# A change to a kernel

A Trainium2 kernel in raw Bass. Each change is traced through the code before it is run; then its result is given, and at the end why.

## The inputs

From the reference program:

~~~python
kernel_name = 'mk_vit_tower_d1_tok_img512_r4_b901d8'
~~~

The reference program's inputs, by name, type and shape:

~~~text
x: float32 [4, 3, 224, 224]
L0_tok_W: float32 [128, 48]
L0_tok_b: float32 [128]
L0_tok_cls: float32 [1, 1, 128]
L0_attn_Wq: float32 [128, 128]
L0_attn_bq: float32 [128]
L0_attn_Wk: float32 [128, 128]
L0_attn_bk: float32 [128]
L0_attn_Wv: float32 [128, 128]
L0_attn_bv: float32 [128]
L0_attn_Wa: float32 [1, 128]
L0_attn_ba: float32 [1]
L0_attn_Wb: float32 [1, 128]
L0_attn_bb: float32 [1]
L0_attn_cwq: float32 [128, 1, 4]
L0_attn_cbq: float32 [128]
L0_attn_cwk: float32 [128, 1, 4]
L0_attn_cbk: float32 [128]
L0_attn_cwv: float32 [128, 1, 4]
L0_attn_cbv: float32 [128]
L0_attn_norm_w: float32 [128]
L0_attn_Wg: float32 [128, 128]
L0_attn_bg: float32 [128]
L0_attn_Wo: float32 [128, 128]
L0_attn_bo: float32 [128]
L0_ffn_gfc1_w: float32 [128, 128]
L0_ffn_gfc1_b: float32 [128]
L0_ffn_gfc2_w: float32 [8, 128]
L0_ffn_gfc2_b: float32 [8]
L0_ffn_W1: float32 [512, 128]
L0_ffn_b1: float32 [512]
L0_ffn_W2: float32 [128, 512]
L0_ffn_b2: float32 [128]
L0_ffn_ln_g: float32 [128]
L0_ffn_ln_b: float32 [128]
L0_ffn_tv_W1: float32 [8, 512, 128]
L0_ffn_tv_b1: float32 [8, 512]
L0_ffn_tv_W2: float32 [8, 128, 512]
L0_ffn_tv_b2: float32 [8, 128]
L0_ffn_tv_ln_g: float32 [8, 128]
L0_ffn_tv_ln_b: float32 [8, 128]
~~~

## The kernel

This version passes the check below. Parts that the changes do not touch are left out, as marked.

~~~python
import concourse.bass as bass
# ... lines 2 to 8 stand in the diff
NB = 4
IMG, PATCH = 224, 4
GRID = IMG // PATCH
TOK = GRID * GRID + 1
D = 128
C = 128
STEPS = -(-TOK // C)
LAST = TOK - C * (STEPS - 1)
PIX = 3 * PATCH * PATCH
KX = PIX + 3
TAPS = 4
HIST = TAPS - 1
LEVELS = 7
EPS = 1e-5
F = 512
FB = F // D
NE = 8
LN_MERGE = 0.03
GROUP = 4
GROUPS = STEPS // GROUP
UNITS = GROUPS + 1
def need(engine, semaphore, value):
    if not isinstance(value, int) or value > 0:
        engine.wait_ge(semaphore, value)
def apart(engine):
    engine.nop(nofuse=True)
def vit_tower(nc, x, tok_WT, tok_b, tok_cls, WqT, bq, WkT, bk, WvT, bv, WaT, ba, WbT, bb, cwqT, cbq, cwkT, cbk,
              cwvT, cbv, norm_w, WgT, bg, WoT, bo, gfc1_wT, gfc1_b, gfc2_wT, gfc2_b, W1, b1, W2, b2, ln_g, ln_b,
              tv_W1, tv_b1, tv_W2, tv_b2, tv_ln_g, tv_ln_b, out):
    ctx = ExitStack()
    with ctx:
        def sb(name, shape, dt=F32):
            return ctx.enter_context(nc.sbuf_tensor(name, shape, dt))
        def sem(name):
# ... lines 43 to 49 stand in the diff
        mask_1 = sb("mask_1", [D, KX])
        ones = sb("ones", [D, D])
        half_neg = sb("half_neg", [D, 4])
        half_pos = sb("half_pos", [D, 4])
        euler = sb("euler", [D, 8])
        We = sb("We", [D, D])
        SA = sb("SA", [D, 516])
        SB = sb("SB", [D, 512])
        Wo_T = sb("Wo_T", [D, D])
        gfc1_T = sb("gfc1_T", [D, D])
        gfc1_bc = sb("gfc1_bc", [D, 1])
        bo_rows = sb("bo_rows", [D, D])
        h1buf = sb("h1buf", [D, NB, STEPS, C])
        xc = h1buf[0:KX, :, :, :].rearrange("p b s c -> p b (s c)")
        ln2 = sb("ln2", [D, STEPS, NB, 2])
        work = sb("work", [D, 25420])
        offset = [0]
        def tile(n, *shape):
            at = offset[0]
            offset[0] += n
            t = work[:, at:at + n]
            if len(shape) == 2:
                return t.rearrange("p (a c) -> p a c", a=shape[0])
            if len(shape) == 3:
                return t.rearrange("p (a b c) -> p a b c", a=shape[0], b=shape[1])
            return t
        xt = [tile(NB * C, NB, C) for _ in range(2)]
# ... lines 77 to 82 stand in the diff
        qT = [tile(NB * D, NB, D) for _ in range(2)]
        decay = tile(NB * C, NB, C)
        cdecay = tile(NB * C, NB, C)
        Bm = [tile(NB * C, NB, C) for _ in range(2)]
# ... lines 87 to 92 stand in the diff
        pairs = tile(NB * 64, NB, 64)
        Y = [tile(NB * C, NB, C) for _ in range(2)]
        X = [tile(NB * C, NB, C) for _ in range(2)]
        state = tile(NB * D, NB, D)
# ... lines 97 to 135 left out
        bank = [ctx.enter_context(nc.psum_tensor(f"bank{i}", [D, 512], F32)) for i in range(8)]
        blk_ps, X_ps, small_ps = bank[0], bank[2], bank[7]
        def by4(t):
            return t[:, :].rearrange("p (b c) -> p b c", b=NB)
        def by32(t):
# ... lines 141 to 148 stand in the diff
        wsum = pro[:, 1794:1795]
        WcT = pro[:, 1920:1920 + D]
        rhs_all = pro[:, 2048:2048 + 516]
        fold = pro[:, 2580:2580 + 516]
        bias_row = pro[0:1, 3100:3100 + 516]
        cb_row = pro[0:1, 3620:3620 + 512]
        onehot2 = pro[0:1, 4140:4140 + D]
        onehot1 = pro[0:1, 4268:4268 + D]
        cwT = pro[0:TAPS, 4410:4410 + 384]
        selA = pro[0:TAPS, 4800:4800 + D]
        selB = pro[0:TAPS, 4930:4930 + D]
        nw_col = pro[:, 5060:5061]
        cwA = pro[:, 5100:5100 + 384]
        cwB = pro[:, 5500:5500 + 384]
# ... lines 163 to 170 stand in the diff
        We_zero = sem("We_zero")
        ones_set = sem("ones_set")
# ... lines 173 to 260 left out
        def half(t, b, k, second):
            m = 1 << k
            if b is None:
                return t.rearrange("p b (n h m) -> p b n h m", h=2, m=m)[:, :, :, second, :]
            return t[:, b, :].rearrange("p (n h m) -> p n h m", h=2, m=m)[:, :, second, :]
        def on(j, lag):
            return not isinstance(j, int) or 0 <= j + lag < STEPS
# ... lines 268 to 291 stand in the diff
            (bias_row[:, 0:128], row1(bk)), (bias_row[:, 128:256], row1(bv)), (bias_row[:, 256:384], row1(bg)),
            (bias_row[:, 384:512], row1(bq)), (bias_row[:, 512:513], row1(ba)), (bias_row[:, 513:514], row1(bb)),
            (cb_row[:, 0:128], row1(cbk)), (cb_row[:, 128:256], row1(cbv)), (cb_row[:, 256:384], row1(cbq)),
            (cwT[:, 0:128], cwkT[:, :]), (cwT[:, 128:256], cwvT[:, :]), (cwT[:, 256:384], cwqT[:, :]),
            (nw_col, col1(norm_w)), (gfc1_bc[:, :], col1(gfc1_b)), (bo_rows[:, :], bo.partition_broadcast(D)),
        ]
        W_IN = 16 * len(weights_early)
        ffn = make_ffn(nc, ctx, sb, sem, work, locals())
# ... lines 300 to 314 stand in the diff
                    if on(j, LF):
                        s = j + LF
# ... lines 317 to 328 left out
                if on(j, LC):
# ... lines 330 to 333 left out
                    nc.scalar.copy(X[p], ident4[:, :, :]).then_inc(X_reset, 1)
# ... lines 335 to 384 left out
                if on(j, LH):
# ... lines 386 to 388 left out
                    nc.scalar.activation(relu_h, by4(bank[5]), ACT.Relu, bias=gfc1_bc[:, 0:1]).then_inc(relu_ready, 1)
                if on(j, LI):
                    s = j + LI
                    act.wait_ge(Xps_done, 6 * s + 6)
                    nc.scalar.copy(X[par][0:64, :, 64:128], by64(X_ps)[0:64]).then_inc(X6_ready, 1)
# ... lines 394 to 398 left out
                if on(j, LE):
                    s = j + LE
                    act.wait_ge(hist_ready, s + 1)
# ... lines 402 to 408 stand in the diff
            nc.gpsimd.memset(ones[:, :], 1.0).then_inc(ones_set, 1)
            nc.gpsimd.memset(masks[:, :, :], 1.0).then_inc(ones_set, 1)
# ... lines 411 to 414 left out
            nc.gpsimd.affine_select(out=ident[:, :], in_=ones[:, :], pattern=[[-1, D]], compare_op=ALU.is_equal,
                                    fill=0.0, base=0, channel_multiplier=1).then_inc(con, 1)
            pool.wait_ge(con, 1)
            nc.gpsimd.affine_select(out=ident0[:, :], in_=ident[:, :], pattern=[[1, D]], compare_op=ALU.is_gt,
# ... lines 419 to 425 stand in the diff
                                    fill=0.0, base=-(PIX + 1), channel_multiplier=0)
            sel = ((selA, 3, 2), (selB, 1, 0))
            for t, low, high in sel:
                nc.gpsimd.affine_select(out=t[:, 0:64], in_=ones[0:TAPS, 0:64], pattern=[[0, 64]],
                                        compare_op=ALU.is_equal, fill=0.0, base=-low, channel_multiplier=1)
                nc.gpsimd.affine_select(out=t[:, 64:128], in_=ones[0:TAPS, 0:64], pattern=[[0, 64]],
                                        compare_op=ALU.is_equal, fill=0.0, base=-high, channel_multiplier=1)
            nc.gpsimd.affine_select(out=onehot2.rearrange("p (h c) -> p h c", h=2), in_=ones[0:1, :].rearrange("p (h c) -> p h c", h=2),
# ... lines 434 to 464 stand in the diff
                    nc.gpsimd.tensor_copy(xt[par][0:KX, :, :], xc[:, :, bass.ds(s * C, C)]).then_inc(xt_ready, 1)
                if on(j, LE):
                    s = j + LE
                    if not isinstance(s, int) or s > 0:
# ... lines 469 to 472 left out
                        nc.gpsimd.tensor_copy(xs[par][0:KX, :, 0:HIST], xs[p][0:KX, :, C:XW]).then_inc(hist_ready, 1)
                    else:
                        nc.gpsimd.memset(xs[par][0:KX, :, 0:HIST], 0.0).then_inc(hist_ready, 1)
                if on(j, LH):
# ... lines 477 to 480 left out
                    nc.gpsimd.tensor_scalar(var2e[:, :], mv2[:, :, 1], EPS, None, ALU.add).then_inc(var2e_ready, 1)
# ... lines 482 to 484 left out
                if on(j, LE):
# ... lines 486 to 489 left out
                    nc.gpsimd.tensor_scalar(var1e[:, :], mv1[:, :, 1], EPS, None, ALU.add).then_inc(var1e_ready, 1)
# ... lines 491 to 495 left out
                    nc.gpsimd.tensor_tensor(rmat, mask_x[:, :].unsqueeze(1).broadcast_to([D, NB, KX]),
                                            rstd1[:, :].unsqueeze(2).broadcast_to([D, NB, KX]), ALU.mult).then_inc(rmask_done, 1)
                    pool.wait_ge(rmask_done, s + 1)
                    nc.gpsimd.tensor_tensor(rmat, rmat, mask_1[:, :].unsqueeze(1).broadcast_to([D, NB, KX]),
                                            ALU.add).then_inc(rmat_ready, 1)
                if on(j, LF):
# ... lines 502 to 507 left out
                    nc.gpsimd.tensor_tensor(sq_q, qT[p], qT[p], ALU.mult).then_inc(sqq_ready, 1)
# ... lines 509 to 516 left out
                if on(j, LF):
# ... lines 518 to 522 left out
                    nc.gpsimd.tensor_tensor(cdecay, decay, cneg[:, :].unsqueeze(2).broadcast_to([D, NB, C]),
                                            ALU.mult).then_inc(cdecay_ready, 1)
                if on(j, LH):
# ... lines 526 to 528 left out
                    n = LAST if isinstance(s, int) and s == STEPS - 1 else C
                    nc.gpsimd.tensor_tensor(gate_sum[:, :, 0:n], gate_sum[:, :, 0:n], relu_h[:, :, 0:n],
                                            ALU.add).then_inc(gate_summed, 1)
# ... lines 532 to 537 left out
                if on(j, LE):
                    s = j + LE
                    pool.wait_ge(h0_kept, s + 1)
                    h = h1buf[:, :, bass.ds(s, 1), :].rearrange("p b s c -> p b (s c)")
# ... lines 542 to 548 stand in the diff
            done = [0]
            def step_done(ins):
                done[0] += 1
                ins.then_inc(pro_dve, 1)
# ... lines 553 to 595 stand in the diff
                    if not on(j, LI):
                        return
# ... lines 598 to 606 left out
                    else:
                        m = 1 << k
                        nc.vector.tensor_tensor(half(newblk[k], None, k, 0), by64(blk_ps).rearrange("p b (n m) -> p b n m", m=m),
                                                masks[:, k, :].unsqueeze(1).broadcast_to([D, NB, 64]).rearrange("p b (n m) -> p b n m", m=m),
                                                ALU.mult).then_inc(blk_ready, 1)
                def grow(k):
# ... lines 613 to 617 left out
                    nc.vector.tensor_tensor(x, by64(X_ps).rearrange("p b (n m) -> p b n m", m=1 << k), x, ALU.add).then_inc(X_ready, 1)
                    dve.wait_ge(X_ready, 5 * s + k + 1)
                    nc.vector.transpose(Y[par].rearrange("p b c -> p (b c)"), X[par].rearrange("p b c -> p (b c)")).then_inc(Y_ready, 1)
                new_blocks(1)
                if on(j, LH):
# ... lines 623 to 626 left out
                    nc.vector.tensor_tensor(h, by4(bank[6]), h, ALU.add).then_inc(h1_ready, 1)
# ... lines 628 to 684 left out
                if on(j, LF):
# ... lines 686 to 688 left out
                    nc.vector.tensor_scalar(expo1[:, :], expo[:, :], 1.0, None, ALU.add).then_inc(expo1_ready, 1)
# ... lines 690 to 694 left out
                if on(j, LC):
# ... lines 696 to 700 left out
                    nc.vector.tensor_tensor(o, by4(bank[6]), QMs, ALU.add).then_inc(o_ready, 1)
                new_blocks(5)
                if on(j, LF):
# ... lines 704 to 706 left out
                    nc.vector.tensor_reduce(vsum[:, :], kvg[p][:, :, D:2 * D], AX.X, ALU.add).then_inc(vsum_ready, 1)
# ... lines 708 to 713 left out
                    nc.vector.tensor_scalar(vmean[:, :], vsum[:, :], 1.0 / D, None, ALU.mult).then_inc(vmean_ready, 1)
# ... lines 715 to 718 left out
                    nc.vector.scalar_tensor_tensor(cneg[:, :], rk2[:, :], -1.0, ab[:, 4:8], ALU.mult, ALU.mult).then_inc(cneg_ready, 1)
                if on(j, LF):
# ... lines 721 to 725 left out
                    nc.vector.tensor_tensor_scan(decay.rearrange("p b c -> p (b c)"), bank[4][:, :],
                                                 ident4[:, :, :].rearrange("p b c -> p (b c)"), 0.0, ALU.mult, ALU.add).then_inc(decay_ready, 1)
                    dve.wait_ge(decay_ready, s + 1)
                    nc.vector.tensor_tensor(glast[:, :], decay[0:1, :, C - 1], ab[0:1, 0:4], ALU.mult).then_inc(glast_ready, 1)
                if on(j, LC):
# ... lines 731 to 733 left out
                    nc.vector.scalar_tensor_tensor(ovar[:, :], so2[:, :], 1.0 / D, qn2e[p][:, :], ALU.mult, ALU.add).then_inc(ovar_ready, 1)
                if on(j, LF):
# ... lines 736 to 738 left out
                    nc.vector.tensor_scalar(qn2e[p][:, :], small_ps[:, 8:12], 1e-24, EPS, ALU.max, ALU.mult).then_inc(qn2_ready, 1)
# ... lines 740 to 746 left out
                if on(j, LF):
# ... lines 748 to 751 left out
                    nc.vector.tensor_tensor(Bm[p], by4(bank[4]), cdecay, ALU.mult).then_inc(B_ready, 1)
                    dve.wait_ge(B_ready, s + 1)
                    nc.vector.tensor_tensor(pairs, Bm[p][:, :, 1:C:2], ident4[:, :, 0:C:2], ALU.mult).then_inc(pairs_ready, 1)
                    dve.wait_ge(pairs_ready, s + 1)
                    need(dve, X_reset, s - 1)
                    nc.vector.tensor_tensor(X[p][:, :, 1:C:2], X[p][:, :, 1:C:2], pairs, ALU.add).then_inc(X_ready, 1)
                    dve.wait_ge(X_ready, 5 * s + 1)
                    nc.vector.transpose(Y[p].rearrange("p b c -> p (b c)"), X[p].rearrange("p b c -> p (b c)")).then_inc(Y_ready, 1)
# ... lines 760 to 769 left out
                if on(j, LE):
# ... lines 771 to 775 left out
                    nc.vector.tensor_tensor(xs[par][0:KX, :, HIST:XW], by4(bank[1])[0:KX], xt[par][0:KX, :, :],
                                            ALU.mult).then_inc(xs_ready, 1)
                if on(j, LF):
# ... lines 779 to 781 left out
                    nc.vector.tensor_tensor(Pm[p], by4(bank[3]), cdecay, ALU.mult).then_inc(P_ready, 1)
                    need(dve, dm_ps, s - 1)
                    for b in range(NB):
                        ins = nc.vector.tensor_scalar(kd[p][:, b, :], kvg[p][:, b, 0:D], cdecay[:, b, C - 1:C], None, ALU.mult)
# ... lines 786 to 789 left out
                    for b in range(NB):
                        ins = nc.vector.tensor_scalar(vt[p][:, b, :], kvg[p][:, b, D:2 * D], vmean[:, b:b + 1], knorm[:, b:b + 1],
                                                      ALU.subtract, ALU.mult)
                    ins.then_inc(vt_ready, 1)
                    dve.wait_ge(g_ps, s + 1)
# ... lines 795 to 819 stand in the diff
                s1, s0, c, h, e = j + LF, j + LI, j + LC, j + LH, j + LE
                def level_blocks(k):
# ... lines 822 to 866 left out
                def kvg_rows(b):
                    t = bank[4 - b % 2]
                    mm(t[:, 0:386], xs[p][:, b, HIST:XW], SA[:, 0:386], start=True, stop=False)
                    mm(t[:, 0:256], xs[p][:, b, 1:1 + C], SB[:, 0:256], start=False, stop=True).then_inc(kvg_ps, 1)
# ... lines 871 to 912 left out
                if F_:
                    pe.wait_ge(kvg_ready, NB * s1 + 3)
                    mm(bank[4][:, :], SA[:, 386:514], xs[p][:, :, HIST:XW], start=True, stop=False)
                    mm(bank[4][:, :], SB[:, 384:512], xs[p][:, :, 1:1 + C], start=False, stop=True).then_inc(q_ps, 1)
# ... lines 917 to 965 left out
                if H_:
# ... lines 967 to 969 left out
                    mm(bank[5][:, :], gfc1_T[:, :], hnT.rearrange("p b c -> p (b c)"), start=True, stop=True).then_inc(gf_ps, 1)
# ... lines 971 to 977 left out
                if E_:
                    pe.wait_ge(rmat_ready, e + 1)
                    need(pe, Y5_ready, s0 + 1)
                    for b in range(NB):
                        ins = mm(by4(bank[1])[0:KX, b, :], rmat[:, b, :], ident[:, :], start=True, stop=True)
                    ins.then_inc(rb_ps, 1)
                if C_:
# ... lines 985 to 987 left out
                    for b in range(NB):
                        ins = tr(by4(bank[5])[:, b, :], og[:, b, :], ident[:, :])
                    ins.then_inc(ogT_ps, 1)
                if C_:
                    pe.wait_ge(ogT_ready, c + 1)
                    need(pe, hnT_ready, h + 1)
                    pe.wait_ge(o_ready, c + 1)
# ... lines 995 to 1001 stand in the diff
    gate_sum, by4 = A["gate_sum"], A["by4"]
    W1, b1, W2, b2, out = A["W1"], A["b1"], A["W2"], A["b2"], A["out"]
    tv_W1, tv_b1, tv_W2, tv_b2 = A["tv_W1"], A["tv_b1"], A["tv_W2"], A["tv_b2"]
    at = [0]
    def tile(*shape):
        n = 1
        for k in shape:
            n *= k
        t = work[:, at[0]:at[0] + n]
        at[0] += n
        if len(shape) == 2:
            t = t.rearrange("p (a c) -> p a c", a=shape[0])
        if len(shape) == 3:
            t = t.rearrange("p (a b c) -> p a b c", a=shape[0], b=shape[1])
        return t
    w1T = [tile(FB, D) for _ in range(2)]
    w2T = [tile(FB, D) for _ in range(2)]
# ... lines 1019 to 1027 left out
    tv1 = sb("tv1", [D, NE, FB, D])
    tv2 = sb("tv2", [D, NE, FB, D])
    w1nat = sb("w1nat", [D, FB, D])
    w2nat = sb("w2nat", [D, FB, D])
# ... lines 1032 to 1045 left out
    g_all = sb("g_all", [D, NB, NE])
# ... lines 1047 to 1061 left out
    mix_step = sem("mix_step")
# ... lines 1063 to 1070 left out
    out_ps = sem("out_ps")
# ... lines 1072 to 1081 left out
    def row1(v):
        return v.rearrange("(a n) -> a n", a=1)
# ... lines 1084 to 1096 left out
    def units(engine, body, image_start=None):
        for b in range(NB):
            if image_start is not None:
                image_start(b)
            u0, par = b * UNITS, b % 2
            start = 0
            if b == 0:
                body(0, 0, 0, 0, GROUP, (0, 1, GROUP), (0, 2, GROUP))
                body(0, 1, 1, 1, GROUP, (0, 2, GROUP), (0, 3, GROUP))
                start = 2
            with engine.Fori(start, GROUPS - 3, 2) as g:
                body(b, g, u0 + g, par, GROUP, (b, g + 1, GROUP), (b, g + 2, GROUP))
                body(b, g + 1, u0 + g + 1, 1 - par, GROUP, (b, g + 2, GROUP), (b, g + 3, GROUP))
            later = ((b + 1, 0, GROUP), (b + 1, 1, GROUP)) if b + 1 < NB else (None, None)
            body(b, GROUPS - 2, u0 + GROUPS - 2, par, GROUP, (b, GROUPS - 1, GROUP), (b, GROUPS, 1))
            body(b, GROUPS - 1, u0 + GROUPS - 1, 1 - par, GROUP, (b, GROUPS, 1), later[0])
            body(b, GROUPS, u0 + GROUPS, par, 1, later[0], later[1])
    def load(sp):
        for dst, src in loads:
            sp.dma_start(dst, src).then_inc(fw_in, 16)
    def sync(sp):
        def body(b, g, u, par, n, nxt, nxt2):
            sp.wait_ge(y_ready, u + 1)
            if n == GROUP:
                dst = out[b, bass.ds(g * (GROUP * C), GROUP * C), :].rearrange("(t p) d -> p t d", p=C)
                sp.dma_start(dst, y[par][:, :, :]).then_inc(y_out[par], 16)
            else:
                sp.dma_start(out[b, (STEPS - 1) * C:TOK, :], y[par][0:LAST, 0, :]).then_inc(y_out[par], 16)
        units(sp, body)
        sp.wait_ge(y_out[0], 16 * (NB * UNITS // 2))
        sp.wait_ge(y_out[1], 16 * (NB * UNITS // 2))
    def vector_early(dve):
        nc.vector.memset(merge_w[:, 0, :], LN_MERGE)
        nc.vector.memset(merge_w[0:1, 1, :], 1.0 - NE * LN_MERGE).then_inc(merge_set, 1)
    def tensor_early(pe):
        pe.wait_ge(merge_set, 1)
        pe.wait_ge(fw_in, LOADED)
        for i in range(2):
            t = bank[4][:, i * D:(i + 1) * D]
# ... lines 1136 to 1152 stand in the diff
            need(dve, fhT_ps, u - 1)
            need(dve, fhnb_ready, u - 1)
            for t in range(n):
                s = g * GROUP + t
                st = ln2[:, bass.ds(s, 1), b, :].rearrange("p s m -> p (s m)")
                ins = nc.vector.tensor_scalar(fhn[par][:, t, :], h1buf[:, b, bass.ds(s, 1), :].rearrange("p s c -> p (s c)"),
                                              st[:, 0:1], st[:, 1:2], ALU.subtract, ALU.mult)
            ins.then_inc(fhn_ready, 1)
        dve.wait_ge(A["gate_summed"], STEPS)
        nc.vector.tensor_reduce(gh[:, :], gate_sum, AX.X, ALU.add).then_inc(gh_sum, 1)
        dve.wait_ge(gh_sum, 1)
        nc.vector.tensor_scalar(ghm[:, :], gh[:, :], 1.0 / TOK, None, ALU.mult).then_inc(gh_ready, 1)
        dve.wait_ge(A["og_ready"], STEPS)
        dve.wait_ge(A["ln2_kept"], STEPS)
# ... lines 1167 to 1169 left out
        dve.wait_ge(fw_in, LOADED)
        nc.vector.tensor_tensor(g_all[:, :, :], bank[0][:, 0:NB * NE].rearrange("p (b e) -> p b e", b=NB),
# ... lines 1172 to 1188 stand in the diff
            nc.vector.tensor_tensor(res[:, 0:n, :], by4(bank[2])[:, 0:n, :], fhnb[par][:, 0:n, :], ALU.add).then_inc(res_ready, 1)
            dve.wait_ge(res_ready, u + 1)
            for t in range(n):
                ins = nc.vector.bn_stats(fst[:, t, :], res[:, t, :])
            ins.then_inc(fst_done, 1)
            dve.wait_ge(fst_done, u + 1)
            apart(dve)
            for t in range(n):
                ins = nc.vector.bn_aggr(fmv[:, t, :], fst[:, t, :])
            ins.then_inc(fmv_ready, 1)
            if nxt2 is not None:
                normed(nxt2[0], nxt2[1], u + 2, par, nxt2[2])
            dve.wait_ge(frs_ready, u + 1)
            need(dve, y1, u)
# ... lines 1203 to 1210 stand in the diff
        nc.scalar.copy(lng_lnb[:, :, :], bank[4][:, 0:2 * D].rearrange("p (a c) -> p a c", a=2)).then_inc(ln_ready, 1)
        act.wait_ge(A["gate_summed"], STEPS)
        act.wait_ge(A["wo_ps"], STEPS)
# ... lines 1214 to 1219 left out
        def body(b, g, u, par, n, nxt, nxt2):
            for f in range(FB):
                act.wait_ge(hid_ps, FB * u + f + 1)
                if f == 0:
                    need(act, out_ps, u)
                nc.scalar.activation(hid[f][:, 0:n * C], bank[(0, 1, 4, 5)[f]][:, 0:n * C], ACT.Relu, bias=b1mix[:, b, f:f + 1]).then_inc(hid_ready, 1)
            if nxt is not None:
                cols_out(u + 1, 1 - par, nxt[2])
        units(act, body)
    def gpsimd(pool):
        def biased(b, u, par, n):
            pool.wait_ge(fhn_ready, u + 1)
            need(pool, res_ready, u - 1)
            nc.gpsimd.tensor_tensor(fhnb[par][:, 0:n, :], fhn[par][:, 0:n, :], b2mix[:, b, :].unsqueeze(1).broadcast_to([D, n, D]), ALU.add).then_inc(fhnb_ready, 1)
# ... lines 1234 to 1236 left out
        def body(b, g, u, par, n, nxt, nxt2):
            pool.wait_ge(fmv_ready, u + 1)
            apart(pool)
            nc.gpsimd.tensor_scalar(fve[:, 0:n], fmv[:, 0:n, 1], EPS, None, ALU.add).then_inc(fve_ready, 1)
            pool.wait_ge(fve_ready, u + 1)
            need(pool, nrm_ready, u)
            nc.gpsimd.tensor_tensor(frs[:, 0:n], fve[:, 0:n], half_neg[:, 0:n], ALU.pow).then_inc(frs_ready, 1)
            if nxt is not None:
                biased(nxt[0], u + 1, 1 - par, nxt[2])
            pool.wait_ge(nrm_ready, u + 1)
            need(pool, y_out[par], (u - par) * 8)
            nc.gpsimd.tensor_tensor(y[par][:, 0:n, :], nrm[:, 0:n, :], lng.unsqueeze(1).broadcast_to([D, n, D]), ALU.mult).then_inc(y1, 1)
            pool.wait_ge(y1, u + 1)
            nc.gpsimd.tensor_tensor(y[par][:, 0:n, :], y[par][:, 0:n, :], lnb.unsqueeze(1).broadcast_to([D, n, D]), ALU.add).then_inc(y2, 1)
            pool.wait_ge(y2, u + 1)
            apart(pool)
            nc.gpsimd.tensor_tensor(y[par][:, 0:n, :], y[par][:, 0:n, :], h1buf[:, b, bass.ds(g * GROUP, n), :], ALU.add).then_inc(y_ready, 1)
        units(pool, body)
    def tensor(pe):
        mm, tr = nc.tensor.matmul, nc.tensor.transpose
# ... lines 1257 to 1266 left out
        mm(bank[0][0:NE, 64:64 + NB], gfc2T[:, :], ghm[:, :], start=True, stop=True).then_inc(g_ps2, 1)
# ... lines 1268 to 1276 left out
        def body(b, g, u, par, n, nxt, nxt2):
            pe.wait_ge(fhT_ready, u + 1)
            w1, w2 = w1T[b % 2], w2T[b % 2]
            def hidden(f):
                need(pe, hid_ready, FB * (u - 1) + f + 1)
                mm(bank[(0, 1, 4, 5)[f]][:, 0:n * C], w1[:, f, :], ghT[par][:, 0:n, :].rearrange("p t c -> p (t c)"), start=True, stop=True).then_inc(hid_ps, 1)
            def project(f):
                pe.wait_ge(hid_ready, FB * u + f + 1)
                if f == 0:
                    need(pe, res_ready, u)
                for t in range(n):
                    ins = mm(by4(bank[2])[:, t, :], hid[f][:, t * C:(t + 1) * C], w2[:, f, :], start=(f == 0 and t == 0),
                             stop=(f == FB - 1), skip_group_check=True)
                if f == FB - 1:
# ... lines 1291 to 1303 stand in the diff
    'Wq', 'bq', 'Wk', 'bk', 'Wv', 'bv', 'Wa', 'ba', 'Wb', 'bb', 'cwq', 'cbq', 'cwk', 'cbk', 'cwv', 'cbv', 'norm_w',
    'Wg', 'bg', 'Wo', 'bo')] + ['L0_ffn_' + n for n in (
        'gfc1_w', 'gfc1_b', 'gfc2_w', 'gfc2_b', 'W1', 'b1', 'W2', 'b2', 'ln_g', 'ln_b', 'tv_W1', 'tv_b1', 'tv_W2',
# ... lines 1307 to 1312 stand in the diff
    from concourse import mybir as _mybir
    from concourse.bass_utils import run_bass_kernel_spmd as _run
    nc = _bacc.Bacc("TRN2", target_bir_lowering=False, num_devices=1)
    arrays, args = {}, []
    for name in _INS:
# ... lines 1318 to 1323 stand in the diff
            a = a.transpose(0, 2, 1)
        elif name.startswith('L0_attn_cw'):
# ... lines 1326 to 1328 left out
        a = _np.ascontiguousarray(a)
        arrays[f"in_{name}_dram"] = a
        args.append(nc.dram_tensor(f"in_{name}_dram", a.shape, _mybir.dt.from_np(a.dtype), kind="ExternalInput").ap())
    args.append(nc.dram_tensor("out_0_dram", (NB, TOK, D), _mybir.dt.float32, kind="ExternalOutput").ap())
# ... lines 1333 to 1335 left out
~~~

## The check

Each version is built for the chip and then run in the instruction-level simulator with its race detector on. The run must end, and the outputs must be finite and agree with the reference within bounds. A version can fail by a data race, a semaphore race, a deadlock, NaN or inf, wrong values, a read of memory that it has not written, or a refusal by the build. The simulator fills memory that was never written with NaN and refuses most reads of bytes that still belong to an earlier tile.

## Change 1, to the kernel above

~~~diff
--- before.py
+++ after.py
@@ -2,7 +2,6 @@
 from concourse import mybir
 from contextlib import ExitStack
 F32 = mybir.dt.float32
-BF16 = mybir.dt.bfloat16
 ALU = mybir.AluOpType
 ACT = mybir.ActivationFunctionType
 AX = mybir.AxisListType
@@ -43,7 +42,6 @@
             return ctx.enter_context(nc.semaphore(name))
         ident = sb("ident", [D, D])
         ident4 = sb("ident4", [D, NB, D])
-        ident_bf = sb("ident_bf", [D, NB, D], BF16)
         ident0 = sb("ident0", [D, D])
         masks = sb("masks", [D, LEVELS, D // 2])
         mask_x = sb("mask_x", [D, KX])
@@ -77,6 +75,7 @@
         XW = HIST + C
         xs = [tile(NB * XW, NB, XW) for _ in range(2)]
         rmat = tile(NB * KX, NB, KX)
+        prologue_start = offset[0]
         kvg = [tile(NB * 3 * D, NB, 3 * D) for _ in range(2)]
         gate_kept = tile(NB * D, NB, D)
         kT = [tile(NB * D, NB, D) for _ in range(2)]
@@ -87,6 +86,7 @@
         Pm = [tile(NB * C, NB, C) for _ in range(2)]
         kd = [tile(NB * D, NB, D) for _ in range(2)]
         vt = [tile(NB * D, NB, D) for _ in range(2)]
+        prologue_end = offset[0]
         newblk = {k: tile(NB * C, NB, C) for k in range(1, 5)}
         N5 = tile(NB * 32, NB, 32)
         N6 = tile(NB * 64, NB, 64)
@@ -141,8 +141,9 @@
             return t[:, 0:NB * 32].rearrange("p (b c) -> p b c", b=NB)
         def by64(t):
             return t[:, 0:NB * 64].rearrange("p (b c) -> p b c", b=NB)
-        offset[0] = 0
-        pro = tile(12288)
+        PRO = 7000
+        pro = work[:, prologue_start:prologue_start + PRO]
+        assert prologue_start + PRO <= prologue_end
         nat = pro[:, 128:128 + 2 * D].rearrange("p (a c) -> p a c", a=2)
         Wc = pro[:, 1664:1664 + D]
         wmean = pro[:, 1792:1793]
@@ -163,8 +164,9 @@
         tmpf = pro[:, 5900:5900 + 516]
         cbs = pro[:, 6420:6420 + 384]
         x_in = sem("x_in")
-        x_const = sem("x_const")
+        we_in = sem("we_in")
         w_in = sem("w_in")
+        zeroed = sem("zeroed")
         con = sem("con")
         pro_pe = sem("pro_pe")
         pro_dve = sem("pro_dve")
@@ -268,24 +270,29 @@
         first, last = -2, STEPS + 1
         LOOP = (4, STEPS - 3)
         assert (LOOP[1] - LOOP[0]) % 2 == 0
-        def iterations(engine, body):
-            for j in range(first, LOOP[0]):
+        def iterations(engine, body, after_first):
+            body(first, first % 2)
+            after_first()
+            for j in range(first + 1, LOOP[0]):
                 body(j, j % 2)
             with engine.Fori(LOOP[0], LOOP[1] - 1, 2) as j:
                 body(j, 0)
                 body(j + 1, 1)
             for j in range(LOOP[1], last + 1):
                 body(j, j % 2)
-        DVE_PRO = 18
+        DVE_PRO = 17
         LE, LF, LI, LC, LH = 2, 1, 0, -1, -2
+        X_FIRST = 4
         block = ctx.enter_context(nc.Block())
         def row1(v):
             return v.rearrange("(a n) -> a n", a=1)
         def col1(v):
             return v.rearrange("(p a) -> p a", a=1)
-        weights_early = [
+        embedding = [
             (We[0:PIX, :], tok_WT[:, :]), (We[PIX:PIX + 1, :], row1(tok_b)),
             (We[PIX + 2:PIX + 3, :], tok_cls.rearrange("a b p -> (a b) p")),
+        ]
+        weights_early = [
             (rhs_all[:, 0:128], WkT[:, :]), (rhs_all[:, 128:256], WvT[:, :]), (rhs_all[:, 256:384], WgT[:, :]),
             (rhs_all[:, 384:512], WqT[:, :]), (rhs_all[:, 512:513], WaT[:, :]), (rhs_all[:, 513:514], WbT[:, :]),
             (nat[:, 0, :], WoT[:, :]), (nat[:, 1, :], gfc1_wT[:, :]),
@@ -300,15 +307,19 @@
         @block.sync
         def _(sp):
             sp.wait_ge(We_zero, 1)
-            for dst, src in weights_early:
+            for dst, src in embedding:
+                sp.dma_start(dst, src).then_inc(we_in, 16)
+            for dst, src in weights_early[0::2]:
                 sp.dma_start(dst, src).then_inc(w_in, 16)
             ffn["load"](sp)
             ffn["sync"](sp)
         @block.scalar
         def _(act):
-            act.wait_ge(x_const, 2)
+            act.dma_start(xc[:, :, 0:X_FIRST * C], x[:, :, 0:X_FIRST * C]).then_inc(x_in, 16)
+            for dst, src in weights_early[1::2]:
+                act.dma_start(dst, src).then_inc(w_in, 16)
             for b in range(NB):
-                act.dma_start(xc[0:PIX, b, 1:TOK], x[:, b, :]).then_inc(x_in, 16)
+                act.dma_start(xc[:, b, X_FIRST * C:], x[:, b, X_FIRST * C:]).then_inc(x_in, 16)
             def body(j, par):
                 p = 1 - par
                 def kvg_out(b):
@@ -402,7 +413,7 @@
                     act.wait_ge(xs_ready, s + 1)
                     need(act, q_ps, s - 1)
                     nc.scalar.copy(xs[par][64:64 + KX, :, 1:XW], xs[par][0:KX, :, 0:XW - 1]).then_inc(xs_shifted, 1)
-            iterations(act, body)
+            iterations(act, body, lambda: None)
             ffn["scalar"](act)
         @block.gpsimd
         def _(pool):
@@ -419,7 +430,6 @@
                                     fill=0.0, base=0, channel_multiplier=0)
             for b in range(NB):
                 nc.gpsimd.tensor_copy(ident4[:, b, :], ident[:, :])
-                nc.gpsimd.tensor_copy(ident_bf[:, b, :], ident[:, :])
             nc.gpsimd.affine_select(out=mask_1[:, :], in_=ones[:, 0:KX], pattern=[[1, KX]], compare_op=ALU.is_equal,
                                     fill=0.0, base=-(PIX + 1), channel_multiplier=0)
             nc.gpsimd.affine_select(out=mask_x[:, :], in_=ones[:, 0:KX], pattern=[[1, KX]], compare_op=ALU.not_equal,
@@ -434,31 +444,29 @@
                                     pattern=[[0, 2], [1, 64]], compare_op=ALU.is_equal, fill=0.0, base=-(PIX + 1), channel_multiplier=0)
             nc.gpsimd.affine_select(out=onehot1, in_=ones[0:1, :], pattern=[[1, D]],
                                     compare_op=ALU.is_equal, fill=0.0, base=-(PIX + 1), channel_multiplier=0).then_inc(con, 1)
-            for k in range(LEVELS):
-                m = 1 << k
-                n = D // (2 * m)
-                v = masks[:, k, :].rearrange("p (n m) -> p n m", m=m)
-                nc.gpsimd.affine_select(out=v, in_=v, pattern=[[-2 * m, n], [0, m]], compare_op=ALU.is_ge,
-                                        fill=0.0, base=-m, channel_multiplier=1).then_inc(con, 1)
-            pool.wait_ge(con, 2 + LEVELS)
-            for k in range(LEVELS):
-                m = 1 << k
-                n = D // (2 * m)
-                v = masks[:, k, :].rearrange("p (n m) -> p n m", m=m)
-                nc.gpsimd.affine_select(out=v, in_=v, pattern=[[2 * m, n], [0, m]], compare_op=ALU.is_ge,
-                                        fill=0.0, base=2 * m - 1, channel_multiplier=-1).then_inc(con, 1)
-            pool.wait_ge(con, 2 + 2 * LEVELS)
-            pool.wait_ge(x_const, 1)
-            nc.gpsimd.affine_select(out=xc[32:KX, :, 0:1], in_=xc[32:KX, :, 0:1], pattern=[[0, NB], [0, 1]], compare_op=ALU.is_ge,
-                                    fill=0.0, base=-(PIX + 1 - 32), channel_multiplier=1)
-            nc.gpsimd.affine_select(out=xc[32:KX, :, 1:TOK], in_=xc[32:KX, :, 1:TOK], pattern=[[0, NB], [0, TOK - 1]],
-                                    compare_op=ALU.is_ge, fill=0.0, base=PIX + 1 - 32, channel_multiplier=-1).then_inc(x_const, 1)
-            pool.wait_ge(pro_dve, DVE_PRO)
-            pool.wait_ge(x_in, 16 * NB)
+            pool.wait_ge(con, 2)
+            pool.wait_ge(zeroed, 1)
+            pool.wait_ge(x_in, 16)
+            def level_masks():
+                for k in range(LEVELS):
+                    m = 1 << k
+                    n = D // (2 * m)
+                    v = masks[:, k, :].rearrange("p (n m) -> p n m", m=m)
+                    nc.gpsimd.affine_select(out=v, in_=v, pattern=[[-2 * m, n], [0, m]], compare_op=ALU.is_ge,
+                                            fill=0.0, base=-m, channel_multiplier=1).then_inc(con, 1)
+                pool.wait_ge(con, 2 + LEVELS)
+                for k in range(LEVELS):
+                    m = 1 << k
+                    n = D // (2 * m)
+                    v = masks[:, k, :].rearrange("p (n m) -> p n m", m=m)
+                    nc.gpsimd.affine_select(out=v, in_=v, pattern=[[2 * m, n], [0, m]], compare_op=ALU.is_ge,
+                                            fill=0.0, base=2 * m - 1, channel_multiplier=-1).then_inc(con, 1)
             def body(j, par):
                 p = 1 - par
                 if on(j, LE):
                     s = j + LE
+                    if isinstance(s, int) and s == X_FIRST:
+                        pool.wait_ge(x_in, 16 * (1 + NB))
                     need(pool, xs_ready, s - 1)
                     need(pool, h0_ps, s - 1)
                     apart(pool)
@@ -542,7 +550,7 @@
                     apart(pool)
                     nc.gpsimd.tensor_tensor(h, h, bo_rows[:, :].unsqueeze(1).broadcast_to([D, NB, D]),
                                             ALU.add).then_inc(h0_biased, 1)
-            iterations(pool, body)
+            iterations(pool, body, level_masks)
             ffn["gpsimd"](pool)
         @block.vector
         def _(dve):
@@ -553,43 +561,42 @@
                 dve.wait_ge(pro_dve, done[0])
             nc.vector.memset(We[:, :], 0.0).then_inc(We_zero, 1)
             ffn["vector_early"](dve)
-            nc.vector.memset(xc[32:KX, :, 0:TOK], 1.0)
-            nc.vector.memset(xc[0:32, :, 0:1], 0.0)
-            nc.vector.memset(xc[0:KX, :, TOK:STEPS * C], 0.0).then_inc(x_const, 1)
-            dve.wait_ge(w_in, W_IN)
-            step_done(nc.vector.tensor_reduce(wsum[0:KX, :], We[0:KX, :], AX.X, ALU.add))
-            step_done(nc.vector.tensor_scalar(wmean[0:KX, :], wsum[0:KX, :], 1.0 / D, None, ALU.mult))
-            step_done(nc.vector.memset(Wc, 0.0))
-            step_done(nc.vector.tensor_scalar(Wc[0:KX, :], We[0:KX, :], wmean[0:KX, :], None, ALU.subtract))
-            step_done(nc.vector.tensor_scalar(Wo_T[:, :], nat[:, 0, :], nw_col, None, ALU.mult))
-            step_done(nc.vector.tensor_copy(gfc1_T[:, :], nat[:, 1, :]))
-            step_done(nc.vector.memset(WcT, 0.0))
-            dve.wait_ge(pro_pe, 1)
-            step_done(nc.vector.tensor_copy(WcT.rearrange("p (h c) -> p h c", h=2)[:, :, 0:KX],
-                                            bank[3][:, 0:KX].unsqueeze(1).broadcast_to([D, 2, KX])))
-            dve.wait_ge(pro_pe, 2)
-            step_done(nc.vector.tensor_copy(fold[:, 0:512], bank[5][:, :]))
-            step_done(nc.vector.tensor_copy(fold[:, 512:514], bank[6][:, 0:2]))
-            dve.wait_ge(pro_pe, 3)
-            for dst, taps in ((SA, bank[0]), (SB, bank[1])):
-                step_done(nc.vector.tensor_tensor(dst[:, 0:256], taps[:, 0:256], fold[:, 0:256], ALU.mult))
-                dst_q = dst[:, 386:514] if dst is SA else dst[:, 384:512]
-                step_done(nc.vector.tensor_tensor(dst_q, taps[:, 256:384], fold[:, 384:512], ALU.mult))
-            step_done(nc.vector.tensor_tensor(SA[:, 0:256], bank[2][:, 0:256], SA[:, 0:256], ALU.add))
-            step_done(nc.vector.tensor_tensor(SA[:, 386:514], bank[2][:, 256:384], SA[:, 386:514], ALU.add))
-            nc.vector.memset(SA[64:128, 256:386], 0.0)
-            nc.vector.tensor_copy(SA[0:64, 256:384], fold[0:64, 256:384])
-            step_done(nc.vector.tensor_copy(SA[0:64, 384:386], fold[0:64, 512:514]))
+            nc.vector.memset(xs[0], 0.0)
+            nc.vector.memset(xs[1], 0.0)
             for t in newblk.values():
                 nc.vector.memset(t, 0.0)
-            dve.wait_ge(con, 2)
-            for t in X:
-                nc.vector.tensor_copy(t, ident4[:, :, :])
             nc.vector.memset(gate_sum, 0.0)
-            nc.vector.memset(state, 0.0)
-            nc.vector.memset(xs[0], 0.0)
-            step_done(nc.vector.memset(xs[1], 0.0))
-            assert done[0] == DVE_PRO
+            nc.vector.memset(state, 0.0).then_inc(zeroed, 1)
+            def fold_weights():
+                dve.wait_ge(con, 2)
+                for t in X:
+                    nc.vector.tensor_copy(t, ident4[:, :, :])
+                dve.wait_ge(we_in, 16 * len(embedding))
+                dve.wait_ge(w_in, W_IN)
+                step_done(nc.vector.tensor_reduce(wsum[0:KX, :], We[0:KX, :], AX.X, ALU.add))
+                step_done(nc.vector.tensor_scalar(wmean[0:KX, :], wsum[0:KX, :], 1.0 / D, None, ALU.mult))
+                step_done(nc.vector.memset(Wc, 0.0))
+                step_done(nc.vector.tensor_scalar(Wc[0:KX, :], We[0:KX, :], wmean[0:KX, :], None, ALU.subtract))
+                step_done(nc.vector.tensor_scalar(Wo_T[:, :], nat[:, 0, :], nw_col, None, ALU.mult))
+                step_done(nc.vector.tensor_copy(gfc1_T[:, :], nat[:, 1, :]))
+                step_done(nc.vector.memset(WcT, 0.0))
+                dve.wait_ge(pro_pe, 1)
+                step_done(nc.vector.tensor_copy(WcT.rearrange("p (h c) -> p h c", h=2)[:, :, 0:KX],
+                                                bank[3][:, 0:KX].unsqueeze(1).broadcast_to([D, 2, KX])))
+                dve.wait_ge(pro_pe, 2)
+                step_done(nc.vector.tensor_copy(fold[:, 0:512], bank[5][:, :]))
+                step_done(nc.vector.tensor_copy(fold[:, 512:514], bank[6][:, 0:2]))
+                dve.wait_ge(pro_pe, 3)
+                for dst, taps in ((SA, bank[0]), (SB, bank[1])):
+                    step_done(nc.vector.tensor_tensor(dst[:, 0:256], taps[:, 0:256], fold[:, 0:256], ALU.mult))
+                    dst_q = dst[:, 386:514] if dst is SA else dst[:, 384:512]
+                    step_done(nc.vector.tensor_tensor(dst_q, taps[:, 256:384], fold[:, 384:512], ALU.mult))
+                step_done(nc.vector.tensor_tensor(SA[:, 0:256], bank[2][:, 0:256], SA[:, 0:256], ALU.add))
+                step_done(nc.vector.tensor_tensor(SA[:, 386:514], bank[2][:, 256:384], SA[:, 386:514], ALU.add))
+                nc.vector.memset(SA[64:128, 256:386], 0.0)
+                nc.vector.tensor_copy(SA[0:64, 256:384], fold[0:64, 256:384])
+                step_done(nc.vector.tensor_copy(SA[0:64, 384:386], fold[0:64, 512:514]))
+                assert done[0] == DVE_PRO
             def body(j, par):
                 p = 1 - par
                 def new_blocks(k):
@@ -795,25 +802,28 @@
                     need(dve, state_ready, s - 1)
                     need(dve, QMs_ready, s - 1)
                     nc.vector.tensor_copy(gs[p][:, :], small_ps[:, 16:24]).then_inc(gs_ready, 1)
-            iterations(dve, body)
+            iterations(dve, body, fold_weights)
             ffn["vector"](dve)
         @block.tensor
         def _(pe):
             mm = nc.tensor.matmul
             tr = nc.tensor.transpose
             pe.wait_ge(con, 2)
-            pe.wait_ge(pro_dve, 4)
-            tr(bank[3][:, 0:D], Wc, ident[:, :]).then_inc(pro_pe, 1)
-            pe.wait_ge(pro_dve, 8)
-            mm(bank[5][:, :], WcT, rhs_all[:, 0:512], start=True, stop=False)
-            mm(bank[5][:, :], onehot2, bias_row[:, 0:512], start=False, stop=True)
-            mm(bank[6][:, 0:2], WcT, rhs_all[:, 512:514], start=True, stop=False)
-            mm(bank[6][:, 0:2], onehot2, bias_row[:, 512:514], start=False, stop=True).then_inc(pro_pe, 1)
-            mm(bank[0][:, 0:384], selA, cwT, start=True, stop=True)
-            mm(bank[1][:, 0:384], selB, cwT, start=True, stop=True)
-            mm(bank[2][:, 0:384], onehot1, cb_row[:, 0:384], start=True, stop=True).then_inc(pro_pe, 1)
-            pe.wait_ge(pro_dve, DVE_PRO)
-            pe.wait_ge(con, 2 + 2 * LEVELS)
+            pe.wait_ge(we_in, 16 * len(embedding))
+            pe.wait_ge(zeroed, 1)
+            def fold_weights():
+                pe.wait_ge(pro_dve, 4)
+                tr(bank[3][:, 0:D], Wc, ident[:, :]).then_inc(pro_pe, 1)
+                pe.wait_ge(pro_dve, 8)
+                mm(bank[5][:, :], WcT, rhs_all[:, 0:512], start=True, stop=False)
+                mm(bank[5][:, :], onehot2, bias_row[:, 0:512], start=False, stop=True)
+                mm(bank[6][:, 0:2], WcT, rhs_all[:, 512:514], start=True, stop=False)
+                mm(bank[6][:, 0:2], onehot2, bias_row[:, 512:514], start=False, stop=True).then_inc(pro_pe, 1)
+                mm(bank[0][:, 0:384], selA, cwT, start=True, stop=True)
+                mm(bank[1][:, 0:384], selB, cwT, start=True, stop=True)
+                mm(bank[2][:, 0:384], onehot1, cb_row[:, 0:384], start=True, stop=True).then_inc(pro_pe, 1)
+                pe.wait_ge(pro_dve, DVE_PRO)
+                pe.wait_ge(con, 2 + 2 * LEVELS)
             def body(j, par):
                 p = 1 - par
                 F_, I_, C_, H_, E_ = on(j, LF), on(j, LI), on(j, LC), on(j, LH), on(j, LE)
@@ -995,7 +1005,7 @@
                     for b in range(NB):
                         ins = mm(by4(bank[6])[:, b, :], ogT[:, b, :], Wo_T[:, :], start=True, stop=True)
                     ins.then_inc(wo_ps, 1)
-            iterations(pe, body)
+            iterations(pe, body, fold_weights)
             ffn["tensor"](pe)
 def make_ffn(nc, ctx, sb, sem, work, A):
     bank, h1buf, ln2, ident, ones = A["bank"], A["h1buf"], A["ln2"], A["ident"], A["ones"]
@@ -1136,17 +1146,17 @@
             nc.tensor.matmul(t, merge_w[:, 0, :], tvln[:, i, :], start=True, stop=False)
             ins = nc.tensor.matmul(t, merge_w[0:1, 1, :], ln_rows[:, i, :], start=False, stop=True)
         ins.then_inc(ln_ps, 1)
-    def mix(dve, b, e, first):
-        n = 2 * NE * b + (0 if first else 2 * e + 2)
-        if first:
-            if b >= 2:
-                dve.wait_ge(out_ps, UNITS * (b - 1))
-        else:
-            dve.wait_ge(mix_step, n)
+    def mix(dve, b, e, place, which=(0, 1)):
+        if isinstance(place, int) and place == 0 and b >= 2:
+            dve.wait_ge(out_ps, UNITS * (b - 1))
         ex = bass.ds(e, 1)
-        for t, tv, nat in ((w1T[b % 2], tv1, w1nat), (w2T[b % 2], tv2, w2nat)):
+        for i in which:
+            if not isinstance(place, int) or place > 0:
+                step = 2 * NE * b + 2 * place if len(which) == 2 else NE * i + place
+                dve.wait_ge(mix_step, step)
+            t, tv, nat = ((w1T[b % 2], tv1, w1nat), (w2T[b % 2], tv2, w2nat))[i]
             nc.vector.scalar_tensor_tensor(t.rearrange("p a c -> p (a c)"), tv[:, ex, :, :].rearrange("p e a c -> p (e a c)"),
-                                           g_all[:, b, ex], (nat[:, :, :] if first else t).rearrange("p a c -> p (a c)"),
+                                           g_all[:, b, ex], (nat[:, :, :] if isinstance(place, int) and place == 0 else t).rearrange("p a c -> p (a c)"),
                                            ALU.mult, ALU.add).then_inc(mix_step, 1)
     def vector(dve):
         def normed(b, g, u, par, n):
@@ -1172,17 +1182,21 @@
                                 gfc2b[:, :].unsqueeze(1).broadcast_to([D, NB, NE]), ALU.add)
         nc.vector.tensor_scalar(g_T[:, :], bank[0][0:NE, 64:64 + NB], gfc2b_col[:, :], None, ALU.add).then_inc(g_ready, 1)
         dve.wait_ge(g_ready, 1)
-        mix(dve, 0, NE - 1, True)
-        for e in range(NE - 1):
-            mix(dve, 0, e, False)
+        for e in range(NE):
+            mix(dve, 0, e, e, which=(0,))
         dve.wait_ge(bias_ps, 1)
         nc.vector.tensor_tensor(b1mix[:, :, :], bank[6][:, 0:NB * FB].rearrange("p (f b) -> p b f", b=NB),
                                 b1nat[:, :].unsqueeze(1).broadcast_to([D, NB, FB]), ALU.add).then_inc(b1_ready, 1)
         nc.vector.tensor_copy(b2mix, by4(bank[7])).then_inc(b2_ready, 1)
+        for e in range(NE):
+            mix(dve, 0, e, e, which=(1,))
         def image_start(b):
             if b + 1 < NB:
-                mix(dve, b + 1, NE - 1, True)
+                mix(dve, b + 1, NE - 1, 0)
+                mix(dve, b + 1, NE - 2, 1)
         def body(b, g, u, par, n, nxt, nxt2):
+            if b + 1 < NB and not (isinstance(g, int) and g == GROUPS):
+                mix(dve, b + 1, g, g + 2)
             dve.wait_ge(out_ps, u + 1)
             dve.wait_ge(fhnb_ready, u + 1)
             need(dve, nrm_ready, u)
@@ -1203,8 +1217,6 @@
             for t in range(n):
                 ins = nc.vector.tensor_scalar(nrm[:, t, :], res[:, t, :], fmv[:, t, 0:1], frs[:, t:t + 1], ALU.subtract, ALU.mult)
             ins.then_inc(nrm_ready, 1)
-            if b + 1 < NB:
-                mix(dve, b + 1, g, False)
         units(dve, body, image_start)
     def scalar(act):
         act.wait_ge(ln_ps, 1)
@@ -1291,13 +1303,15 @@
                     ins.then_inc(out_ps, 1)
             for f in range(FB):
                 hidden(f)
+            if isinstance(u, int) and u == 0:
+                pe.wait_ge(mix_step, 2 * NE)
             project(0)
             project(1)
             if nxt is not None:
                 to_cols(u + 1, 1 - par, nxt[2])
             project(2)
             project(3)
-        units(pe, body, lambda b: pe.wait_ge(mix_step, 2 * NE * (b + 1)))
+        units(pe, body, lambda b: pe.wait_ge(mix_step, 2 * NE * (b + 1) if b else NE))
     return {"sync": sync, "vector": vector, "scalar": scalar, "gpsimd": gpsimd, "tensor": tensor,
             "load": load, "vector_early": vector_early}
 _INS = ['x'] + ['L0_tok_' + n for n in ('W', 'b', 'cls')] + ['L0_attn_' + n for n in (
@@ -1307,6 +1321,13 @@
         'tv_b2', 'tv_ln_g', 'tv_ln_b')]
 _TRANSPOSED = ['L0_tok_W'] + ['L0_attn_' + n for n in ('Wq', 'Wk', 'Wv', 'Wa', 'Wb', 'Wg', 'Wo')] + [
     'L0_ffn_gfc1_w', 'L0_ffn_gfc2_w', 'L0_ffn_W1', 'L0_ffn_W2']
+def patch_vectors(_np, pixels):
+    x = _np.zeros((KX, NB, STEPS * C), pixels.dtype)
+    x[0:PIX, :, 1:TOK] = pixels
+    x[PIX, :, 1:TOK] = 1
+    x[PIX + 1, :, 0:TOK] = 1
+    x[PIX + 2, :, 0] = 1
+    return x
 def kernel(**inputs):
     import numpy as _np
     import concourse.bacc as _bacc
@@ -1318,6 +1339,7 @@
         a = _np.asarray(inputs[name])
         if name == 'x':
             a = a.reshape(NB, 3, GRID, PATCH, GRID, PATCH).transpose(1, 3, 5, 0, 2, 4).reshape(PIX, NB, GRID * GRID)
+            a = patch_vectors(_np, a)
         elif name in _TRANSPOSED:
             a = a.T
         elif name in ('L0_ffn_tv_W1', 'L0_ffn_tv_W2'):
~~~

### Trace

1. The diff in order.
 - `BF16` and `ident_bf` go, with Pool's copies into `ident_bf`.
 - `pro` moves from `work` offset 0 to `prologue_start`, 7000 floats, asserted to end by `prologue_end`.
 - Semaphores: `x_const` goes; `we_in` and `zeroed` come.
 - `iterations` gains `after_first`, run after `body(-2)`. `DVE_PRO` is 17. `X_FIRST = 4`.
 - `embedding` (3 DMAs, `we_in`) splits from `weights_early`, whose `w_in` DMAs now alternate between SP and ACT.
 - x arrives packed by the host: one DMA for columns 0:512, then four for the rest, all on `x_in` from ACT.
 - Pool: level masks move after `body(-2)`; waits on `pro_dve` and all of `x_in` are replaced by `zeroed` and `x_in >= 16`.
 - DVE: memsets first, `fold_weights` after `body(-2)`. PE: the fold matmuls likewise.
 - FFN: `mix` takes `place` and `which`; PE waits on `mix_step` in two parts for image 0.
 - Host: `patch_vectors`.

2. Shapes. `TOK` = 56*56+1 = 3137, `STEPS` = 25, `LAST` = 65, `KX` = 51. The host array is [51, 4, 3200], matching `xc`. Row 48 is 1 at the patches, row 49 is 1 for all real tokens, row 50 is 1 at token 0. The old memsets and selects give the same pattern: row 48 kept at 1 for columns from 1, row 49 at 1, row 50 at 1 only in column 0. Padding columns are zero. Values agree.

3. Does `pro` fit and stay clear of `body(-2)`? `prologue_start` = 1024 + 1048 + 204 = 2276. The tiles visible from there are `kvg` 3072, `gate_kept` 512, `kT` 1024, `qT` 1024, `decay` and `cdecay` 1024, `Bm`, `Pm`, `kd`, `vt` 4096: 10752 floats, above 7000. The last view, `cbs`, ends at 6804. `xt`, `xs` and `rmat` lie below the region; `newblk`, `X`, `Y` and `state` lie above `prologue_end`. At j = -2 only `LE` is on (s = 0; `LF` would give -1), and its printed accesses use `xt`, `xs`, `rmat` and h1buf. No overlap shows.

4. The `DVE_PRO` count: seven steps up to `WcT` memset, 8 for the copy, 9 and 10 for `fold`, four in the tap loop to 14, two adds to 16, the `SA[0:64, 384:386]` copy to 17. PE's waits at 4 and 8 match `Wc` and `WcT`. PE waits for 17 and `con` 16 before `body(-1)`. Pool's `con` values are 2, then 9, then 16. Pool issues its masks after its own `body(-2)`, which needs the other engines' `body(-2)` only, so no cycle is visible.

5. `zeroed`: DVE memsets `xs`, `newblk`, `gate_sum`, `state`, and the last increments. Pool and PE wait for 1 before they begin, so Pool's `memset(xs[par][0:KX, :, 0:HIST], 0.0)` follows. ACT's shift waits for `xs_ready`, which follows from DVE. Closed by those waits.

6. The x DMAs. Pool waits `x_in >= 16`, then copies `xc` step 0 into `xt`. Five DMAs add to `x_in` with no wait between them. The Trainium skill's DMA page states that completion is not FIFO per issuing engine, and that two DMAs in flight on one semaphore let a wait pass early. So 16 can be made partly of increments from the later loads, while `xc[:, :, 0:512]` is not all there. On the chip this is a real hazard. Whether the detector takes five DMAs of one ACT queue as ordered is not shown. The later `16 * (1 + NB)` = 80 at s = 4 (j = 2, a static int) is the full total and is sound.

7. Which readers lost the ordering that Pool's `wait_ge(pro_dve, DVE_PRO)` carried? That wait followed DVE's `wait_ge(w_in, W_IN)`, so every early weight had landed before any Pool body. Pool's remaining starting waits are `con` 2, `zeroed` 1, `x_in` 16. Pool's printed weight read is in the last `LE` block:
 `pool.wait_ge(h0_kept, s + 1)`, `apart(pool)`, `nc.gpsimd.tensor_tensor(h, h, bo_rows[:, :]...)`.
 `bo_rows` is the last entry of `weights_early`, index 22 of 23, loaded by `weights_early[0::2]` on SP with `w_in`.

8. Could another engine pass the order on before this read? It runs in Pool's `body(-2)` with s = 0, needing `h0_kept >= 1`. DVE waits for `w_in` only inside `fold_weights`, after its `body(-2)`. PE waits for `we_in` = 48, `con` 2 and `zeroed` before its `body(-2)`; `we_in` covers `We` rows, not `bo_rows`. ACT issues half of the weights but waits for none. The line producing `h0_kept` is left out. If it lies in an engine's j = -2 body, as all the printed `LE` work does, then no `w_in` wait stands before it. Pool's first read of `bo_rows` is then unordered with its DMA. `apart` is a nop and supplies no order.

9. Would time hide it? `bo_rows` is issued fifteenth on SP, after `We_zero`, and competes with the x loads. It may land before `h0_kept`, so values may even come out right; if not, unwritten memory would be read. A detector checking ordering sees a DMA write and a Pool read joined by no semaphore in either case.

10. Other early users of weights. `gfc1_bc` (ACT, `LH`) and `Wo_T` are used from s = 0 at j = 2 and j = 1, after PE's 17. `gfc1_T`, `SA` and `SB` follow the same wait. `ident4` in DVE's `X` copy has `con` 2. Fold matmuls overwrite banks 0 to 3, 5 and 6; `bank[1]` from `rb_ps` is read by DVE before its fold, so `pro_dve` 4 orders it. The bank of h0 and its `h0_kept` reader are left out and cannot be closed here.

11. FFN mix. Image 0: the first loop counts 0 to 8 on w1, the second waits 8 + place on w2 to 16; PE waits 8, then 16 before `project(0)` at u = 0. Image b+1: places 0 and 1 with experts 7 and 6, then places 2 to 7 with experts g = 0 to 5; base 16(b+1), wait 16(b+1) + 2*place. For b+1 = 1, place 7 waits 16 + 14 = 30, two writes give 32, PE's value for image 1. g = 6 is excluded. Reuse of `w1T[0]` for image 2 waits `out_ps` 7. Each expert is added once and the base only at place 0.

12. Weighing. Layout, counts and mix hold. Two ordering faults remain: the partial `x_in` wait, which depends on whether same-queue DMAs count as ordered, and the read of `bo_rows` in `body(-2)`, for which no printed wait on `w_in` is left. The second needs no assumption about DMA order beyond `h0_kept` coming from `body(-2)`. The forecast is a data race on `bo_rows` between SP's DMA and Pool's add, with a semaphore race on `x_in` as the nearest alternative.

Verdict before the run: it fails with a data race (chance of passing: 10 in 100).

### Result

The version failed with a semaphore race.

~~~text
SemaphoreRace: Activation (I-251) increments semaphore 100:x_in from 16 to 32 and is not ordered after Pool (I-1318)'s wait for it >= 16, which can be met by Activation (I-239) (incremented it to 16) and also by this update: on hardware the wait may pass after either.
~~~

## Trying a fix

Step 6 found it: Activation's I-239 takes `x_in` to 16 and its later load I-251 to 32, unordered with Pool's wait I-1318. Those increments must follow the first load. Steps 7 and 8 likely show a second gap: `bo_rows` needs `w_in` on Pool.

~~~diff
--- before.py
+++ after.py
@@ -319,4 +319,5 @@
             for dst, src in weights_early[1::2]:
                 act.dma_start(dst, src).then_inc(w_in, 16)
+            act.wait_ge(x_in, 16)
             for b in range(NB):
                 act.dma_start(xc[:, b, X_FIRST * C:], x[:, b, X_FIRST * C:]).then_inc(x_in, 16)
@@ -546,4 +547,6 @@
                 if on(j, LE):
                     s = j + LE
+                    if isinstance(s, int) and s == 0:
+                        pool.wait_ge(w_in, W_IN)
                     pool.wait_ge(h0_kept, s + 1)
                     h = h1buf[:, :, bass.ds(s, 1), :].rearrange("p b s c -> p b (s c)")
~~~

Activation issues the four later loads only after the first load's 16, so their increments follow those that Pool counted; 80 stays the full total. Pool waits for all 23 weight DMAs before reading `bo_rows`. Neither wait depends on later Pool work, so no cycle shows, and no semaphore is added. The remaining risk is a hidden race in left-out lines, above all on the PSUM banks of body(-2) that the fold matmuls overwrite. Chance of passing: 77 in 100.

The patched version passed the check.

The run confirms that the patched version passes the check; it was not run on a chip. The `act.wait_ge(x_in, 16)` line cures the reported race, but the later x loads no longer overlap the first. The `w_in` hunk rests on the left-out producer of `h0_kept`, and no run tested it alone. It holds Pool's first bias add, and the level masks after it, for all 23 weights, where the add needs only `bo_rows`.

## Why change 1 failed

For a wait for at least a count, an uncounted increment is safe when it is ordered after the wait, or after the increments that the wait counted. The patch supplies the second order. Before the change, four loads shared `x_in` safely, because Pool waited for `16 * NB`, their full total.

A chip could be harmed (not run). By the rule for k on the Trainium skill's DMA page, 51 partitions give k = 3 on HWDGE, so the sequencer posts 13 at once. A second such load's 13 makes 26, and the wait passes whether or not step 0 has landed.

The trace in hindsight. Step 6 had the cause and left it unsettled: "Whether the detector takes five DMAs of one ACT queue as ordered is not shown." The page it cites already denies FIFO completion per issuing engine, and the five DMAs have no wait between them, which together with Pool's wait for only 16 of their 80 is enough for a semaphore race.

Step 12 then ranked wrongly. It put `bo_rows` first as needing no assumption about DMA order "beyond `h0_kept` coming from `body(-2)`", which is itself an assumption. The printed order pointed the other way: `pool.wait_ge(x_in, 16)` stands before `iterations(pool, body, level_masks)`, and the `bo_rows` add is inside that body, so Pool reaches the wait first.

The `bo_rows` fault of steps 7 to 9 is likely real, but the failing run stopped without reporting it. In the patched version Pool waits `w_in` for `W_IN` before that add, which closes it wherever `h0_kept` is produced. The counts in steps 3, 4, 9 and 11 hold when recounted.

To carry over. When one load is split so that compute may start after its first part, check that each wait below a semaphore's full total cannot be met by the later DMAs' increments. A wait on a semaphore that several DMAs in flight share is safe if it asks for the sum of all of them; otherwise order the later ones after the wait or after the first has landed, or give the first its own semaphore.
